# A change to a kernel

A Trainium2 kernel in raw Bass. Each change is traced through the code before it is run; then its result is given, and at the end why.

## The inputs

From the reference program:

~~~python
kernel_name = 'mk_gnn_ffn_d1_gnn_r32_6dbdd2'
~~~

The reference program's inputs, by name, type and shape:

~~~text
x: float32 [625, 512]
src: int32 [20000]
dst: int32 [20000]
edge_attr_8: float32 [20000, 8]
edge_attr_8_n2: float32 [20000, 8]
L0_gnn_Wqkv: float32 [512, 1536]
L0_gnn_bqkv: float32 [1536]
L0_gnn_Wo: float32 [512, 512]
L0_gnn_bo: float32 [512]
L0_gnn_ln1_g: float32 [512]
L0_gnn_ln1_b: float32 [512]
L0_gnn_W1: float32 [512, 2048]
L0_gnn_b1: float32 [2048]
L0_gnn_W2: float32 [2048, 512]
L0_gnn_b2: float32 [512]
L0_gnn_ln2_g: float32 [512]
L0_gnn_ln2_b: float32 [512]
L0_ffn_gate_w: float32 [8, 512]
L0_ffn_biases: float32 [8]
L0_ffn_w1: float32 [8, 512, 1024]
L0_ffn_w3: float32 [8, 512, 1024]
L0_ffn_w2: float32 [8, 1024, 512]
L0_ffn_sw1: float32 [512, 1024]
L0_ffn_sw3: float32 [512, 1024]
L0_ffn_sw2: float32 [1024, 512]
~~~

## The kernel

This version passes the check below. Parts that the changes do not touch are left out, as marked.

~~~python
from contextlib import ExitStack
import concourse.bass as bass
from concourse import mybir
P = 128
F32 = mybir.dt.float32
I32 = mybir.dt.int32
U32 = mybir.dt.uint32
F32R = mybir.dt.float32r
ALU = mybir.AluOpType
ACT = mybir.ActivationFunctionType
AX = mybir.AxisListType
N = 625
D = 512
DC = D // P
H = 8
DH = D // H
NE = 20000
FF = 4 * D
HID = 1024
HC = HID // P
EX = 8
NT = -(-N // P)
NP = NT * P
HALF = NP // 2
LAST = N - (NT - 1) * P
# ... lines 26 to 28 left out
BPT = P // BN
CT = 5
CHUNK = CT * P
EP, EJ = 125, NE // 125
# ... lines 33 to 35 left out
STAGES = 6
UW = 256
UM = UW // P
UNITS = HID // UW
SLOT = 4096
CB = 2
CAP = CB * P
# ... lines 43 to 48 left out
def program(nc, x, src, dst, edge_attr_8, edge_attr_8_n2, Wqkv, bqkv, Wo, bo, ln1_g, ln1_b, W1, b1, W2, b2,
            ln2_g, ln2_b, gate_w, biases, w1, w3, w2, sw1, sw3, sw2, out):
    with ExitStack() as ctx:
        def sb(name, shape, dt=F32):
            return ctx.enter_context(nc.sbuf_tensor(name, shape, dt))
        semaphores = {}
        def sem(name):
            if name not in semaphores:
                semaphores[name] = ctx.enter_context(nc.semaphore(name))
            return semaphores[name]
        w_hi = sb("weights_hi", [P, 4 * SLOT])
        xs = sb("xs", [P, NT, D])
        hT = sb("hT", [P, DC, NP])
        vs = sb("vs", [P, NT, D])
        iota_n = sb("iota_n", [P, NP])
        ident = sb("ident", [P, P])
        ones = sb("ones", [P, P])
        below = sb("below", [P, P])
        small = sb("small", [P, 64])
        gate_sb = sb("gate", [P, 80])
        tab_f = sb("tab_f", [1, 3 * NB + 1])
        tab = sb("tab", [1, 2 * NB + 1], I32)
        most = sb("most", [1, 1], I32)
        psum = [ctx.enter_context(nc.psum_tensor(f"ps{i}", [P, 512], F32)) for i in range(8)]
        logits_d = nc.dram_tensor("logits_scratch", [NB, H, BN, NP], F32, kind="Internal").ap()
        rec_d = nc.dram_tensor("record_scratch", [NE + CHUNK, REC], F32, kind="Internal").ap()
        rows_d = nc.dram_tensor("slot_rows", [EX * CAP, D], F32, kind="Internal").ap()
        y_d = nc.dram_tensor("slot_results", [EX * CAP, D], F32, kind="Internal").ap()
        w_in = [sem(f"w_in{i}") for i in range(2)]
        def memory(stage, name, shape):
            return stage.enter_context(nc.sbuf_tensor(name, shape, F32))
        def two_slots(stage, name, n=2 * SLOT):
            return (memory(stage, f"weights_lo_{name}", [P, n]), memory(stage, f"work_{name}", [P, 12 * NP]))
        def all_slots(w_lo):
            return [w[:, i * SLOT:(i + 1) * SLOT] for w, n in ((w_lo, 2), (w_hi, 4)) for i in range(n)]
        with ExitStack() as graph_layer:
            wo = memory(graph_layer, "wo", [P, DC, D])
            with ExitStack() as attention_part:
                big = memory(attention_part, "big", [P, 16, NP])
                with ExitStack() as stage:
                    w_lo, work = two_slots(stage, "before", DC * 3 * D + 4 * EJ + D)
                    projections(nc, sem, src, dst, edge_attr_8, edge_attr_8_n2, x, Wqkv, bqkv, Wo, W1, W2, ln1_g, ln1_b,
                                rec_d, rows_d, logits_d, wo, w_lo, w_hi, big, xs, hT, vs, work, small, tab_f, tab,
                                iota_n, ident, ones, below, psum)
                attention(nc, sem, rec_d, logits_d, big, hT, vs, iota_n, ident, ones, tab, small, psum)
                attention_any(nc, sem, rec_d, logits_d, big, hT, vs, iota_n, ident, ones, tab, small, psum)
# ... lines 95 to 103 stand in the diff
        with ExitStack() as stage:
            big = memory(stage, "big_all", [P, 16, NP])
            w_lo, work = two_slots(stage, "all")
            experts_all(nc, sem, w_in, w1, w3, w2, out, all_slots(w_lo), big, xs, hT, work, gate_sb, most, psum)
class Order:
    def __init__(self, eng, sem, base=0):
        self.eng, self.sem, self.base, self.n = eng, sem, base, 0
    def done(self, ins):
        ins.then_inc(self.sem, 1)
        self.n += 1
    def wait(self):
        self.eng.wait_ge(self.sem, self.base + self.n)
    def link(self, ins):
        self.done(ins)
        self.wait()
def projections(nc, sem, src, dst, edge_attr_8, edge_attr_8_n2, x, Wqkv, bqkv, Wo, W1, W2, ln1_g, ln1_b, rec_d,
                rows_d, logits_d, wo, w_lo, w_hi, big, xs, hT, vs, work, small, tab_f, tab, iota_n, ident, ones, below, psum):
    free = big.rearrange("p a n -> p (a n)")[0:EP, 8 * NP:16 * NP]
    ints = free[:, 0:2 * EJ].bitcast(I32).rearrange("p (a j) -> p a j", a=2)
    blk_i = free[:, 2 * EJ:3 * EJ].bitcast(I32)
    blk = free[:, 3 * EJ:4 * EJ]
    near = free[:, 4 * EJ:(4 + H) * EJ]
    path = free[:, (4 + H) * EJ:(4 + 2 * H) * EJ]
    rec = free[:, (4 + 2 * H) * EJ:(4 + 2 * H + REC) * EJ].rearrange("p (j c) -> p j c", c=REC)
    eq = w_hi[0:EP, 0:EJ * NB].rearrange("p (j b) -> p j b", b=NB)
    pos = w_hi[0:EP, EJ * NB:2 * EJ * NB].rearrange("p (j b) -> p j b", b=NB)
    rest_lo = w_lo[:, DC * 3 * D:]
    e_up = rest_lo[0:EP, 0:EJ]
    e_down = rest_lo[0:EP, EJ:2 * EJ]
    ends = rest_lo[0:EP, 2 * EJ:2 * EJ + 2 * NB]
    pad = rest_lo[:, 3 * EJ:3 * EJ + CT * REC]
    zeros = rest_lo[:, 4 * EJ:4 * EJ + D]
    ends_t = small[0:2 * NB, 60:61]
    loaded, consts, edge_own, edge_turned, stored, tabled, poolown, eq_used = map(
# ... lines 138 to 140 left out
    w1 = w_hi[:, 0:DC * FF].rearrange("p (c n) -> p c n", c=DC)
    w2 = w_hi[:, 2 * SLOT:2 * SLOT + DC * FF].rearrange("p (c n) -> p c n", n=D)
# ... lines 143 to 146 left out
    stage = [work[:, (6 + i) * NP:(7 + i) * NP] for i in range(STAGES)]
# ... lines 148 to 155 left out
    (x_in, vec_in, wqkv_in, later_in, zeroed, own, stds, rows, turned, moved, qk_ps, qk_sb, v_ps, v_sb, s_ps, s_act,
     s_dve, bqk_ready) = map(sem, (
# ... lines 158 to 161 left out
    scale = float(D) ** -0.5
    with nc.Block() as block:
        @block.sync
        def _(sp):
            full, rest = node_tiles(x)
            sp.wait_ge(zeroed, 1)
            sp.dma_start(xs[:, 0:NT - 1, :], full).then_inc(x_in, 16)
            sp.dma_start(xs[0:LAST, NT - 1, :], rest).then_inc(x_in, 16)
# ... lines 170 to 174 left out
            sp.dma_start(bqk_row, bqkv[0:2 * D].rearrange("(m p) -> m p", p=P)).then_inc(vec_in, 16)
            for to, vec in ((g1, ln1_g), (s1, ln1_b), (bv, bqkv[2 * D:3 * D])):
                sp.dma_start(to, vec.rearrange("(a n) -> a n", a=1).broadcast_to([P, D])).then_inc(vec_in, 16)
# ... lines 178 to 180 left out
            sp.dma_start(rows_d.rearrange("(a p) n -> p a n", p=P),
                         zeros.unsqueeze(1).broadcast_to([P, EX * CB, D])).then_inc(stored, 16)
# ... lines 183 to 186 left out
            sp.dma_start(w1, W1.rearrange("(c p) n -> p c n", p=P)).then_inc(later_in, 16)
            sp.dma_start(w2, W2.rearrange("(c p) n -> p c n", p=P)).then_inc(later_in, 16)
            for i, (h, t) in enumerate(pairs):
                done = s_act if i % 2 == 0 else s_dve
                sp.wait_ge(done, i // 2 + 1)
                sp.dma_start(logits_d[t * BPT:(t + 1) * BPT, h, :, :].rearrange("b l s -> b l s"),
                             stage[i % STAGES]).then_inc(s_out[i % STAGES], 16)
# ... lines 194 to 198 left out
        def _(pool):
            exact = dict(allow_small_or_imprecise_dtypes=True)
            pool.memset(xs[:, NT - 1, :], 0.0).then_inc(zeroed, 1)
            pool.memset(ident[:, :], 0.0).then_inc(poolown, 1)
            pool.memset(pad, 0.0).then_inc(poolown, 1)
            pool.memset(below[:, :], 1.0).then_inc(poolown, 1)
# ... lines 205 to 207 left out
            pool.iota(iota_n[:, :], [[1, NP]], base=0, channel_multiplier=0, **exact).then_inc(consts, 1)
            pool.iota(e_up, [[1, EJ]], base=1, channel_multiplier=EJ, **exact).then_inc(consts, 1)
            pool.iota(e_down, [[-1, EJ]], base=NE, channel_multiplier=-EJ, **exact).then_inc(consts, 1)
            pool.memset(ones[:, :], 1.0).then_inc(consts, 1)
# ... lines 212 to 216 left out
        def _(dve):
            o = Order(dve, own)
            dve.memset(eps, EPS).then_inc(own, 1)
# ... lines 220 to 282 left out
        def _(act):
# ... lines 284 to 305 left out
        def _(pe):
# ... lines 307 to 355 left out
        def sb(name, shape, dt=F32):
            t = stage.enter_context(nc.sbuf_tensor(name, shape, dt))
            return t[(slice(None),) * len(shape)]
        X = [sb(f"biases{i}", [P, CT, P]) for i in range(2)]
        R = sb("bias_exp", [P, CT, P])
        Rhi, Rlo = ([sb(f"bias_exp_{name}{i}", [P, CT, P], F32R) for i in range(2)] for name in ("hi", "lo"))
        onehot = [sb(f"onehot{i}", [P, CT, NP], F32R) for i in range(2)]
        S = [sb(f"logits{i}", [P, NP]) for i in range(2)]
# ... lines 364 to 372 left out
def attention_blocks(nc, sem, rec_d, logits_d, big, hT, vs, iota_n, ident, ones, tab, small, psum,
# ... lines 374 to 390 left out
    half = BPT // 2
    with nc.Block() as block:
        @block.sync
        def _(sp):
# ... lines 395 to 427 left out
        def _(pool):
            longest = pool.value_load(tab[0:1, 2 * NB:2 * NB + 1], min_val=-NE, max_val=NE)
            with pool.If(longest < CHUNK + 1):
# ... lines 431 to 433 left out
                def biases(b, k, came):
# ... lines 435 to 475 left out
        def _(dve):
            longest = dve.value_load(tab[0:1, 2 * NB:2 * NB + 1], min_val=-NE, max_val=NE)
            with dve.If(longest < CHUNK + 1):
# ... lines 479 to 498 left out
                def weights(b, k):
                    lo, hi = psW[k % 2]
# ... lines 501 to 554 left out
        def _(act):
            longest = act.value_load(tab[0:1, 2 * NB:2 * NB + 1], min_val=-NE, max_val=NE)
            with act.If(longest < CHUNK + 1):
# ... lines 558 to 566 left out
                def logs(b, k):
                    wait_past(act, w_ready, b + 1)
                    wait_past(act, inv_ready, b)
                    lo, hi = psW[k % 2]
# ... lines 571 to 578 left out
                def keep(b, k, used):
                    wait_past(act, p_turned, b + 1)
                    wait_past(act, o_ready, used)
                    lo = psP[0][:, :].rearrange("s (t h d) -> s t h d", t=4, h=H)
# ... lines 583 to 607 left out
        def _(pe):
            longest = pe.value_load(tab[0:1, 2 * NB:2 * NB + 1], min_val=-NE, max_val=NE)
            with pe.If(longest < CHUNK + 1):
# ... lines 611 to 617 left out
                def sums(b, k, part):
                    lo, hi = psW[k % 2]
# ... lines 620 to 631 left out
                def turn(b):
                    wait_past(pe, p_ready, b + 1)
                    wait_past(pe, pt_ready, b)
                    for t in range(NT):
                        to = psP[t // 4][:, (t % 4) * P:(t % 4 + 1) * P]
# ... lines 637 to 671 left out
def feed_forward(nc, sem, x, bo, ln2_g, ln2_b, b1, b2, wo, w_hi, xs, hT, vs, work, small, ident, psum):
    with ExitStack() as stage:
        def sb(name, shape, dt=F32R):
            t = stage.enter_context(nc.sbuf_tensor(name, shape, dt))
            return t[(slice(None),) * len(shape)]
        parts = ("hi", "lo")
        rows_T = [sb(f"ff_rows_{part}", [P, DC, NP]) for part in parts]
        w1s = [[sb(f"ff_w1_{part}{i}", [P, DC, P]) for part in parts] for i in range(2)]
        w2s = [[sb(f"ff_w2_{part}{i}", [P, D]) for part in parts] for i in range(4)]
        hid = [[sb(f"ff_hidden_{part}{i}", [P, NP]) for part in parts] for i in range(2)]
        h32 = [sb(f"ff_hidden{i}", [P, NP], F32) for i in range(2)]
        feed_forward_units(nc, sem, x, bo, ln2_g, ln2_b, b1, b2, wo, w_hi, xs, hT, vs, work, small, ident, psum,
                           rows_T, w1s, w2s, hid, h32)
def feed_forward_units(nc, sem, x, bo, ln2_g, ln2_b, b1, b2, wo, w_hi, xs, hT, vs, work, small, ident, psum,
                       rows_T, w1s, w2s, hid, h32):
    w1 = w_hi[:, 0:DC * FF].rearrange("p (c n) -> p c n", c=DC)
    w2 = w_hi[:, 2 * SLOT:2 * SLOT + DC * FF].rearrange("p (c n) -> p c n", n=D)
# ... lines 689 to 699 left out
    up_bank = psum[NT:8]
    (vec_in, x_in, zeroed, own, stds, rows, turned, moved, rows_lo, o_ps, b1_turned, b1_ready, split_hi, split_lo, u_ps,
     u_sb, h_hi, h_lo, y_ps, y_sb, eps_set) = map(sem, (
         "ff_vec_in", "ff_x_in", "ff_zeroed", "ff_own", "ff_stds", "ff_rows", "ff_turned", "ff_moved", "ff_rows_lo",
         "o_ps", "b1_turned", "b1_ready", "ff_split_hi", "ff_split_lo", "u_ps", "u_sb", "ff_h_hi", "ff_h_lo", "y_ps",
         "y_sb", "ff_eps"))
    with nc.Block() as block:
        @block.sync
        def _(sp):
# ... lines 709 to 716 left out
        def _(pool):
            pool.memset(xin[:, NT - 1, :], 0.0).then_inc(zeroed, 1)
        @block.vector
        def _(dve):
            def weights_lo(m):
                dve.wait_ge(split_hi, 2 * m + 1)
                dve.tensor_tensor(w1s[m % 2][1], w1[:, :, m * P:(m + 1) * P], w1s[m % 2][0], ALU.subtract)\
                   .then_inc(split_lo, 1)
                dve.wait_ge(split_hi, 2 * m + 2)
                dve.tensor_tensor(w2s[m % 4][1], w2[:, m, :], w2s[m % 4][0], ALU.subtract).then_inc(split_lo, 1)
# ... lines 727 to 729 left out
            dve.wait_ge(vec_in, 80)
# ... lines 731 to 736 left out
            dve.wait_ge(stds, 1)
            o.link(dve.reciprocal(rstd, std))
            def low_rows(t):
                dve.wait_ge(moved, t + 1)
                dve.tensor_tensor(rows_T[1][:, :, t * P:(t + 1) * P],
                                  psum[2 + t % 2][:, :].rearrange("p (c n) -> p c n", c=DC),
                                  rows_T[0][:, :, t * P:(t + 1) * P], ALU.subtract).then_inc(rows_lo, 1)
            for t in range(NT):
                r = hrow[t % 2]
                if t >= 2:
                    dve.wait_ge(turned, t - 1)
                o.link(dve.tensor_scalar(r, xs[:, t, :], mv[:, t, 0:1], rstd[:, t:t + 1], ALU.subtract, ALU.mult))
                o.link(dve.tensor_tensor(r, r, g2, ALU.mult))
                dve.tensor_tensor(r, r, s2, ALU.add).then_inc(rows, 1)
# ... lines 751 to 755 left out
            for m in range(MC):
                if m + 1 < MC:
                    weights_lo(m + 1)
                dve.wait_ge(h_hi, m + 1)
                dve.tensor_tensor(hid[m % 2][1], h32[m % 2], hid[m % 2][0], ALU.subtract).then_inc(h_lo, 1)
# ... lines 761 to 765 left out
            for t in range(NT):
                dve.wait_ge(y_ps, t + 1)
                dve.tensor_tensor(xs[:, t, :], xs[:, t, :], psum[t][:, :], ALU.add).then_inc(y_sb, 1)
        @block.scalar
        def _(act):
            def weights_hi(m):
                if m >= 2:
                    act.wait_ge(u_ps, 2 * (m - 1))
                act.activation(w1s[m % 2][0], w1[:, :, m * P:(m + 1) * P], ACT.Copy).then_inc(split_hi, 1)
                act.activation(w2s[m % 4][0], w2[:, m, :], ACT.Copy).then_inc(split_hi, 1)
            weights_hi(0)
            act.wait_ge(eps_set, 1)
            act.wait_ge(own, 4 * NT)
            act.activation(std, mv[:, :, 1], ACT.Sqrt, bias=eps).then_inc(stds, 1)
            for t in range(NT):
                act.wait_ge(turned, t + 1)
                act.activation(rows_T[0][:, :, t * P:(t + 1) * P],
                               psum[2 + t % 2][:, :].rearrange("p (c n) -> p c n", c=DC), ACT.Copy).then_inc(moved, 1)
            act.wait_ge(b1_ready, 1)
            for m in range(MC):
                if m + 1 < MC:
                    weights_hi(m + 1)
                for half in range(2):
                    i = 2 * m + half
                    act.wait_ge(u_ps, i + 1)
                    if m >= 2:
                        act.wait_ge(h_lo, m - 1)
# ... lines 793 to 795 left out
                act.activation(hid[m % 2][0], h32[m % 2], ACT.Copy).then_inc(h_hi, 1)
        @block.tensor
        def _(pe):
            passes = ((0, 0), (0, 1), (1, 0))
            for t in range(NT):
                if t >= 2:
                    pe.wait_ge(own, 4 * (t - 2) + 1)
# ... lines 803 to 805 left out
                last.then_inc(o_ps, 1)
            pe.wait_ge(vec_in, 80)
            pe.transpose(psum[7][:, 0:MC], b1_row, ident[0:MC, 0:MC]).then_inc(b1_turned, 1)
            for t in range(NT):
                pe.wait_ge(rows, t + 1)
                if t >= 2:
                    pe.wait_ge(rows_lo, t - 1)
                for c in range(DC):
                    last = pe.transpose(psum[2 + t % 2][:, c * P:(c + 1) * P], hrow[t % 2][:, c * P:(c + 1) * P],
                                        ident[:, :])
                last.then_inc(turned, 1)
            pe.wait_ge(rows_lo, NT)
            pe.wait_ge(b1_ready, 1)
            def down(m):
                pe.wait_ge(h_lo, m + 1)
                pe.wait_ge(split_lo, 2 * m + 2)
                for t in range(NT):
                    for i, (hp, wp) in enumerate(passes):
                        last = pe.matmul(psum[t][:, :], hid[m % 2][hp][:, t * P:(t + 1) * P], w2s[m % 4][wp],
                                         start=m == 0 and i == 0, stop=m == MC - 1 and i == 2)
                    if m == MC - 1:
                        last.then_inc(y_ps, 1)
            for m in range(MC):
                pe.wait_ge(split_lo, 2 * m + 1)
                for half in range(2):
                    k = 2 * m + half
                    if k >= 3:
                        pe.wait_ge(u_sb, k - 2)
                    for i, (wp, xp) in enumerate(passes):
                        for c in range(DC):
                            last = pe.matmul(up_bank[k % 3][:, 0:HALF], w1s[m % 2][wp][:, c, :],
                                             rows_T[xp][:, c, half * HALF:(half + 1) * HALF], start=i == 0 and c == 0,
                                             stop=i == 2 and c == DC - 1)
                    last.then_inc(u_ps, 1)
# ... lines 840 to 882 stand in the diff
        def _(pool):
            pool.wait_ge(slots_ready, 1)
            fullest = pool.value_load(most[0:1, 0:1], min_val=0, max_val=NP)
            with pool.If(fullest < CAP + 1):
                for t in range(NT):
                    n = P if t < NT - 1 else LAST
                    for k in range(2):
                        pool.indirect_dma_start(
                            out=rows_d, out_offset=bass.IndirectOffsetOnAxis(ap=slot_i[0:n, k, t:t + 1], axis=0),
                            in_=vs[0:n, t, :], in_offset=None).then_inc(scattered, 16)
                pool.wait_ge(scattered, 16 * 2 * NT)
        @block.vector
        def _(dve):
            o = Order(dve, own)
            for t in range(NT):
                o.done(dve.bn_stats(stats[:, t, :], xs[:, t, :]))
            o.wait()
            for t in range(NT):
                o.done(dve.bn_aggr(mv[:, t, :], stats[:, t, :]))
            dve.wait_ge(stds, 1)
            o.link(dve.reciprocal(rstd, std))
            for t in range(NT):
# ... lines 905 to 913 stand in the diff
                o.done(dve.max(topb[:, t, :], sbias[:, t, :]))
            o.wait()
            for t in range(NT):
                o.done(dve.max_index(idx[:, t, :], topb[:, t, :], sbias[:, t, :]))
# ... lines 918 to 953 stand in the diff
            o.link(dve.tensor_tensor(cum, cum, base, ALU.add))
            o.link(dve.tensor_tensor(cum, cum, first_slot.unsqueeze(1).broadcast_to([P, NT, EX]), ALU.add))
            for k, pick in enumerate((pick0, pick1)):
# ... lines 957 to 991 stand in the diff
                pe.wait_ge(rows, t + 1)
                if t >= 2:
                    pe.wait_ge(moved, t - 1)
                for c in range(DC):
# ... lines 996 to 1037 stand in the diff
                slot_i=gate_sb[:, 60:70].bitcast(I32).rearrange("p (k t) -> p k t", k=2))
def expert_parts(slots, s, a, b, c):
    return ((slots[s].rearrange("p (c n) -> p c n", c=DC), a.rearrange("(c p) n -> p c n", p=P)),
            (slots[s + 1].rearrange("p (c n) -> p c n", c=DC), b.rearrange("(c p) n -> p c n", p=P)),
            (slots[s + 2].rearrange("p (c n) -> p c n", n=D), c.rearrange("(c p) n -> p c n", p=P)))
def one_expert(w, e):
    return w[bass.ds(e, 1), :, :].rearrange("a k n -> (a k) n")
def experts_routed(nc, sem, w_in, w1, w3, w2, rows_d, y_d, out, slots, xs, hT, vs, gate_sb, most, ident, psum):
    with ExitStack() as stage:
        def sb(name, shape, dt=F32):
            t = stage.enter_context(nc.sbuf_tensor(name, shape, dt))
            return t[(slice(None),) * len(shape)]
        parts = ("hi", "lo")
        w1s, w3s = ([[sb(f"{w}_{part}{i}", [P, DC, UW], F32R) for part in parts] for i in range(2)]
                    for w in ("w1", "w3"))
        w2s = [[sb(f"w2_{part}{i}", [P, UM, D], F32R) for part in parts] for i in range(4)]
        xT = [[sb(f"xT_{part}{i}", [P, DC, CAP], F32R) for part in parts] for i in range(2)]
        hid = [[sb(f"hidden_{part}{i}", [P, UM, CAP], F32R) for part in parts] for i in range(2)]
        h32 = [sb(f"hidden{i}", [P, UM, CAP]) for i in range(2)]
        gated = [sb(f"gated{i}", [P, CAP]) for i in range(UM)]
        y_st = [sb(f"y_stage{i}", [P, D]) for i in range(CB)]
        routed_units(nc, sem, w_in, w1, w3, w2, rows_d, y_d, out, slots, xs, hT, vs, gate_sb, most, ident, psum,
                     w1s, w3s, w2s, xT, hid, h32, gated, y_st)
def routed_units(nc, sem, w_in, w1, w3, w2, rows_d, y_d, out, slots, xs, hT, vs, gate_sb, most, ident, psum,
                 w1s, w3s, w2s, xT, hid, h32, gated, y_st):
    names = gate_views(gate_sb)
    prob, slot_i = names["prob"], names["slot_i"]
    got = (hT.rearrange("p c n -> p (c n)").rearrange("p (t n) -> p t n", t=NT), vs)
    xrow = [vs[:, 2 * k:2 * k + CB, :] for k in range(2)]
    raw1, raw3, raw2 = (p[0] for p in expert_parts(slots, 3, w1[0], w3[0], w2[0]))
    raw = [(raw1[:, :, u * UW:(u + 1) * UW], raw3[:, :, u * UW:(u + 1) * UW], raw2[:, u * UM:(u + 1) * UM, :])
           for u in range(UNITS)]
    (x_turned, x_hi, x_lo, w_hi_ready, w_lo_ready, a_ps, a_sb, b_sb, h_hi, h_lo, y_ps, y_sb, sums,
     stored) = map(sem, (
# ... lines 1072 to 1074 left out
    raw_in = [sem(f"raw_in{i}") for i in range(UNITS)]
# ... lines 1076 to 1078 left out
    def wait_raw(eng, e, u):
        if isinstance(e, int) and e == 0:
            eng.wait_ge(w_in[0], 48)
        else:
            eng.wait_ge(raw_in[u], e * 48)
    with nc.Block() as block:
        @block.sync
        def _(sp):
            fullest = sp.value_load(most[0:1, 0:1], min_val=0, max_val=NP)
            with sp.If(fullest < CAP + 1):
# ... lines 1089 to 1095 left out
                def expert(e, k, last):
                    next_e, x_first = number(e + 1), number((e + 2) * CAP)
                    split = [number((e * UNITS + u) * 3 + 3) for u in range(UNITS)]
# ... lines 1099 to 1103 left out
                    for u in range(UNITS):
                        if not (last and k == 1):
                            wait_past(sp, w_lo_ready, split[u])
                            for to, frm in zip(raw[u], (
# ... lines 1108 to 1111 left out
                                sp.dma_start(to, frm).then_inc(raw_in[u], 16)
                        if u == 2 and not (isinstance(e, int) and e == 0):
                            for blk in range(CB):
                                wait_past(sp, y_sb, y_made[blk])
# ... lines 1116 to 1125 left out
                for blk in range(CB):
                    sp.wait_ge(y_sb, (EX - 1) * CB + (blk + 1))
                    store((EX - 1) * CAP + blk * P, blk)
                for t in range(NT):
                    n = P if t < NT - 1 else LAST
                    sp.wait_ge(sums, 2 * t + 2)
                    sp.dma_start(out[t * P:t * P + n, :], xs[0:n, t, :]).then_inc(stored, 16)
                sp.wait_ge(stored, 16 * NT)
        @block.gpsimd
        def _(pool):
            fullest = pool.value_load(most[0:1, 0:1], min_val=0, max_val=NP)
            with pool.If(fullest < CAP + 1):
                for blk in range(CB):
                    pool.wait_ge(y_out[blk], 16 * EX)
# ... lines 1140 to 1147 left out
        def _(dve):
            fullest = dve.value_load(most[0:1, 0:1], min_val=0, max_val=NP)
            with dve.If(fullest < CAP + 1):
                def weights_lo(v, u, n):
                    to = ((w1s, w3s)[n][u % 2] if n < 2 else w2s[u])
                    wait_past(dve, w_hi_ready, v * 3 + (n + 1))
                    dve.tensor_tensor(to[1], raw[u][n], to[0], ALU.subtract).then_inc(w_lo_ready, 1)
                def rows_lo(e, k):
# ... lines 1156 to 1161 left out
                def hidden(v, u, m):
                    wait_past(dve, a_sb, v * UM + (m + 1))
                    wait_past(dve, a_ps, v * UM + (m + 1))
                    wait_past(dve, h_lo, v - 1)
                    dve.tensor_tensor(h32[u % 2][:, m, :], gated[m], psum[2 * m + 1][:, 0:CAP], ALU.mult)\
                       .then_inc(b_sb, 1)
# ... lines 1168 to 1208 left out
        def _(act):
            fullest = act.value_load(most[0:1, 0:1], min_val=0, max_val=NP)
            with act.If(fullest < CAP + 1):
                def weights_hi(v, e, u, n):
                    to = ((w1s, w3s)[n][u % 2] if n < 2 else w2s[u])
                    if n == 0:
                        wait_raw(act, e, u)
                        wait_past(act, a_ps, (v - 1) * UM)
                    act.activation(to[0], raw[u][n], ACT.Copy).then_inc(w_hi_ready, 1)
                def rows_hi(e, k):
# ... lines 1219 to 1250 left out
        def _(pe):
            fullest = pe.value_load(most[0:1, 0:1], min_val=0, max_val=NP)
            with pe.If(fullest < CAP + 1):
                passes = ((0, 0), (0, 1), (1, 0))
# ... lines 1255 to 1262 left out
                def up(v, e, k, u):
                    if u == 0:
                        wait_past(pe, x_lo, e + 1)
                    for m in range(UM):
                        wait_past(pe, b_sb, v * UM + (m + 1 - UM))
                        for n, w in enumerate((w1s, w3s)):
                            if m == 0:
                                wait_past(pe, w_lo_ready, v * 3 + (n + 1))
                            for i, (wp, xp) in enumerate(passes):
                                for c in range(DC):
                                    last = pe.matmul(psum[2 * m + n][:, 0:CAP], w[u % 2][wp][:, c, m * P:(m + 1) * P],
                                                     xT[k][xp][:, c, :], start=i == 0 and c == 0,
                                                     stop=i == 2 and c == DC - 1)
                        last.then_inc(a_ps, 1)
                def down(v, e, u):
                    wait_past(pe, h_lo, v + 1)
                    wait_past(pe, w_lo_ready, v * 3 + 3)
                    for blk in range(CB):
                        if u == 0:
                            wait_past(pe, y_sb, e * CB + (blk + 1 - CB))
                        for m in range(UM):
                            for i, (hp, wp) in enumerate(passes):
                                last = pe.matmul(psum[4 + blk][:, :], hid[u % 2][hp][:, m, blk * P:(blk + 1) * P],
                                                 w2s[u][wp][:, m, :], start=u == 0 and m == 0 and i == 0,
                                                 stop=u == UNITS - 1 and m == UM - 1 and i == 2)
                        if u == UNITS - 1:
                            last.then_inc(y_ps, 1)
# ... lines 1290 to 1307 left out
def experts_all(nc, sem, w_in, w1, w3, w2, out, slots, big, xs, hT, work, gate_sb, most, psum):
    gates = gate_views(gate_sb)["gates"]
    gated = [work[:, 6 * D + i * HALF:6 * D + (i + 1) * HALF] for i in range(2)]
    (a_ps, a_sb, b_sb, y_ps, y_sb, stored) = map(sem, (
        "re_a_ps", "re_a_sb", "re_b_sb", "re_y_ps", "re_y_sb", "re_stored"))
    with nc.Block() as block:
        @block.sync
        def _(sp):
# ... lines 1316 to 1334 left out
        def _(dve):
# ... lines 1336 to 1357 left out
        def _(act):
# ... lines 1359 to 1371 left out
        def _(pe):
# ... lines 1373 to 1401 left out
        def sb(name, shape):
            t = stage.enter_context(nc.sbuf_tensor(name, shape, F32))
            return t[(slice(None),) * len(shape)]
# ... lines 1405 to 1409 left out
def attention_chunks(nc, sem, rec_d, logits_d, big, hT, vs, iota_n, ident, ones, tab, small, psum,
# ... lines 1411 to 1416 left out
    lo, hi = psum[1], psum[2]
# ... lines 1418 to 1427 left out
    with nc.Block() as block:
        @block.sync
        def _(sp):
# ... lines 1431 to 1447 left out
        def _(pool):
# ... lines 1449 to 1473 left out
        def _(dve):
# ... lines 1475 to 1526 left out
        def _(act):
# ... lines 1528 to 1560 left out
        def _(pe):
            longest = pe.value_load(tab[0:1, 2 * NB:2 * NB + 1], min_val=-NE, max_val=NE)
            with pe.If(longest > CHUNK):
# ... lines 1564 to 1566 left out
                with pe.Fori(0, NT) as j:
                    with pe.Fori(0, BPT) as k:
# ... lines 1569 to 1590 left out
                        for t in range(NT):
                            to = psP[t // 4][:, (t % 4) * P:(t % 4 + 1) * P]
# ... lines 1593 to 1621 left out
~~~

## The check

Each version is built for the chip and then run in the instruction-level simulator with its race detector on. The run must end, and the outputs must be finite and agree with the reference within bounds. A version can fail by a data race, a semaphore race, a deadlock, NaN or inf, wrong values, a read of memory that it has not written, or a refusal by the build. The simulator fills memory that was never written with NaN and refuses most reads of bytes that still belong to an earlier tile.

## Change 1, to the kernel above

~~~diff
--- before.py
+++ after.py
@@ -95,9 +95,8 @@
             work = memory(graph_layer, "work_ff", [P, 12 * NP])
             feed_forward(nc, sem, x, bo, ln2_g, ln2_b, b1, b2, wo, w_hi, xs, hT, vs, work, small, ident, psum)
         with ExitStack() as stage:
-            big = memory(stage, "big_shared", [P, 16, NP])
-            w_lo, work = two_slots(stage, "after")
-            routing(nc, sem, w_in, gate_w, biases, w1, w3, w2, sw1, sw3, sw2, rows_d, all_slots(w_lo), big, xs, hT,
+            w_lo, work = memory(stage, "weights_lo_shared", [P, 2 * SLOT]), memory(stage, "gate_work", [P, 1300])
+            routing(nc, sem, w_in, gate_w, biases, w1, w3, w2, sw1, sw3, sw2, rows_d, all_slots(w_lo), xs, hT,
                     vs, work, gate_sb, iota_n, below, ones, most, small, ident, psum)
         experts_routed(nc, sem, w_in, w1, w3, w2, rows_d, y_d, out, all_slots(w_hi), xs, hT, vs, gate_sb, most, ident,
                        psum)
@@ -840,43 +839,69 @@
                 if m:
                     down(m - 1)
             down(MC - 1)
-def routing(nc, sem, w_in, gate_w, biases, w1, w3, w2, sw1, sw3, sw2, rows_d, slots, big, xs, hT, vs, work, gate_sb, iota_n,
+def routing(nc, sem, w_in, gate_w, biases, w1, w3, w2, sw1, sw3, sw2, rows_d, slots, xs, hT, vs, work, gate_sb, iota_n,
             below, ones, most, small, ident, psum):
-    hidden_T = big[:, 0:HC, :]
-    gate_row = work[0:EX, 2 * D:3 * D]
-    bias_r = work[:, 3 * D:3 * D + EX]
-    gate_t = work[:, 3 * D + 8:3 * D + 8 + DC * EX].rearrange("p (c e) -> p c e", c=DC)
+    with ExitStack() as stage:
+        def sb(name, shape, dt=F32R):
+            t = stage.enter_context(nc.sbuf_tensor(name, shape, dt))
+            return t[(slice(None),) * len(shape)]
+        parts = ("hi", "lo")
+        rows_T = [sb(f"sh_rows_{part}", [P, DC, NP]) for part in parts]
+        w1s, w3s = ([[sb(f"sh_{w}_{part}{i}", [P, DC, P]) for part in parts] for i in range(2)] for w in ("w1", "w3"))
+        w2s = [[sb(f"sh_w2_{part}{i}", [P, D]) for part in parts] for i in range(4)]
+        hid = [[sb(f"sh_hidden_{part}{i}", [P, NP]) for part in parts] for i in range(2)]
+        h32 = [sb(f"sh_hidden{i}", [P, NP], F32) for i in range(2)]
+        gated = [sb(f"sh_gated{i}", [P, HALF], F32) for i in range(2)]
+        routing_units(nc, sem, w_in, gate_w, biases, w1, w3, w2, sw1, sw3, sw2, rows_d, slots, xs, hT, vs, work,
+                      gate_sb, iota_n, below, ones, most, small, ident, psum, rows_T, w1s, w3s, w2s, hid, h32, gated)
+def routing_units(nc, sem, w_in, gate_w, biases, w1, w3, w2, sw1, sw3, sw2, rows_d, slots, xs, hT, vs, work, gate_sb,
+                  iota_n, below, ones, most, small, ident, psum, rows_T, w1s, w3s, w2s, hid, h32, gated):
+    gate_row = work[0:EX, 0:D]
+    bias_r = work[:, D:D + EX]
+    gate_t = work[:, D + 8:D + 8 + DC * EX].rearrange("p (c e) -> p c e", c=DC)
     names = gate_views(gate_sb)
     gates, prob, slot_i = names["gates"], names["prob"], names["slot_i"]
     sc, sbias, top, topb, pick0, pick1, cum, tot, base, picked = (
-        work[:, 4 * D + 200 + 40 * i:4 * D + 240 + 40 * i].rearrange("p (t e) -> p t e", t=NT) for i in range(10))
-    idx = work[:, 4 * D + 600:4 * D + 640].bitcast(U32).rearrange("p (t e) -> p t e", t=NT)
-    idx_f = work[:, 4 * D + 640:4 * D + 680].rearrange("p (t e) -> p t e", t=NT)
-    psums = work[:, 4 * D + 680:4 * D + 685]
-    first_slot = work[:, 4 * D + 688:4 * D + 696]
-    slot_f = work[:, 4 * D + 700:4 * D + 710].rearrange("p (k t) -> p k t", k=2)
-    count = work[:, 4 * D + 712:4 * D + 720]
-    most_f = work[:, 4 * D + 720:4 * D + 721]
-    weighed = work[:, 4 * D + 740:4 * D + 780].rearrange("p (t e) -> p t e", t=NT)
-    gated = [work[:, 6 * D + i * HALF:6 * D + (i + 1) * HALF] for i in range(2)]
+        work[:, D + 40 + 40 * i:D + 80 + 40 * i].rearrange("p (t e) -> p t e", t=NT) for i in range(10))
+    idx = work[:, D + 600:D + 640].bitcast(U32).rearrange("p (t e) -> p t e", t=NT)
+    idx_f = work[:, D + 640:D + 680].rearrange("p (t e) -> p t e", t=NT)
+    psums = work[:, D + 680:D + 685]
+    first_slot = work[:, D + 688:D + 696]
+    slot_f = work[:, D + 700:D + 710].rearrange("p (k t) -> p k t", k=2)
+    count = work[:, D + 712:D + 720]
+    most_f = work[:, D + 720:D + 721]
+    weighed = work[:, D + 740:D + 780].rearrange("p (t e) -> p t e", t=NT)
     eps = small[:, 0:1]
     std = small[:, 10:15]
     rstd = small[:, 15:20]
     mv = small[:, 20:30].rearrange("p (t c) -> p t c", c=2)
     stats = small[:, 30:60].rearrange("p (t c) -> p t c", c=6)
-    (vec_in, own, stds, rows, turned, moved, gate_turned, sc_ps, best, exp_out, a_ps, a_sb, b_sb, y_ps, y_sb, sh_in,
+    (vec_in, own, stds, rows, turned, moved, gate_turned, sc_ps, best, exp_out, a_ps, a_sb, b_sb, y_ps, y_sb,
      picks_ready, cum_ps, slots_ready, scattered) = map(sem, (
          "ro_vec_in", "ro_own", "ro_stds", "ro_rows", "ro_turned", "ro_moved", "gate_turned", "sc_ps", "best",
-         "ro_exp_out", "sh_a_ps", "sh_a_sb", "sh_b_sb", "sh_y_ps", "sh_y_sb", "sh_in", "picks_ready", "cum_ps",
+         "ro_exp_out", "sh_a_ps", "sh_a_sb", "sh_b_sb", "sh_y_ps", "sh_y_sb", "picks_ready", "cum_ps",
          "slots_ready", "scattered"))
-    sh1, sh3, sh2 = (p[0] for p in expert_parts(slots, 0, sw1, sw3, sw2))
+    shared_in = [sem(f"shared_in{i}") for i in range(UNITS)]
+    rows_hi, rows_lo, split_hi, split_lo, h_hi, h_lo = map(sem, ("sh_rows_hi", "sh_rows_lo", "sh_split_hi",
+                                                                 "sh_split_lo", "sh_h_hi", "sh_h_lo"))
+    shared = expert_parts(slots, 0, sw1, sw3, sw2)
+    def unit(n, a, m):
+        return a[:, m, :] if n == 2 else a[:, :, m * P:(m + 1) * P]
+    def split(n, m):
+        return w2s[m % 4] if n == 2 else (w1s, w3s)[n][m % 2]
+    up_bank = psum[NT:8]
+    gate_ps, score_ps = psum[7][:, HALF:HALF + DC * EX], psum[6][:, HALF:HALF + NT * EX]
+    cum_bank, tot_bank = psum[6][:, HALF + NT * EX:HALF + 2 * NT * EX], psum[7][:, HALF + NT * EX:HALF + 2 * NT * EX]
     with nc.Block() as block:
         @block.sync
         def _(sp):
             sp.dma_start(gate_row, gate_w).then_inc(vec_in, 16)
             sp.dma_start(bias_r, biases.rearrange("(a n) -> a n", a=1).broadcast_to([P, EX])).then_inc(vec_in, 16)
-            for to, frm in expert_parts(slots, 0, sw1, sw3, sw2):
-                sp.dma_start(to, frm).then_inc(sh_in, 16)
+            for u in range(UNITS):
+                for n, (to, frm) in enumerate(shared):
+                    cut = (slice(None), slice(u * UM, (u + 1) * UM)) if n == 2 else \
+                        (slice(None), slice(None), slice(u * UW, (u + 1) * UW))
+                    sp.dma_start(to[cut], frm[cut]).then_inc(shared_in[u], 16)
             for to, frm in expert_parts(slots, 3, w1[0], w3[0], w2[0]):
                 sp.dma_start(to, frm).then_inc(w_in[0], 16)
         @block.gpsimd
@@ -905,9 +930,37 @@
                 dve.tensor_scalar(vs[:, t, :], xs[:, t, :], mv[:, t, 0:1], rstd[:, t:t + 1], ALU.subtract,
                                   ALU.mult).then_inc(rows, 1)
             dve.wait_ge(gate_turned, 1)
-            o.link(dve.tensor_copy(gate_t, psum[7][:, 0:DC * EX].rearrange("p (c e) -> p c e", c=DC)))
+            o.link(dve.tensor_copy(gate_t, gate_ps.rearrange("p (c e) -> p c e", c=DC)))
+            for t in range(NT):
+                dve.wait_ge(rows_hi, t + 1)
+                cut = slice(t * P, (t + 1) * P)
+                dve.tensor_tensor(rows_T[1][:, :, cut], hT[:, :, cut], rows_T[0][:, :, cut], ALU.subtract)\
+                   .then_inc(rows_lo, 1)
+            def weights_lo(m, n):
+                dve.wait_ge(split_hi, 3 * m + n + 1)
+                dve.tensor_tensor(split(n, m)[1], unit(n, shared[n][0], m), split(n, m)[0], ALU.subtract)\
+                   .then_inc(split_lo, 1)
+            def hidden(m, half):
+                i = 2 * m + half
+                dve.wait_ge(a_sb, i + 1)
+                dve.wait_ge(a_ps, 2 * i + 2)
+                if m >= 2:
+                    dve.wait_ge(h_lo, m - 1)
+                dve.tensor_tensor(h32[m % 2][:, half * HALF:(half + 1) * HALF], gated[i % 2],
+                                  up_bank[(2 * i + 1) % 3][:, 0:HALF], ALU.mult).then_inc(b_sb, 1)
+            def chunk(m):
+                for n in range(3):
+                    if m + 1 < HC:
+                        weights_lo(m + 1, n)
+                    if n < 2:
+                        hidden(m, n)
+                dve.wait_ge(h_hi, m + 1)
+                dve.tensor_tensor(hid[m % 2][1], h32[m % 2], hid[m % 2][0], ALU.subtract).then_inc(h_lo, 1)
+            for n in range(3):
+                weights_lo(0, n)
+            chunk(0)
             dve.wait_ge(sc_ps, 1)
-            o.link(dve.tensor_copy(sc, psum[6][:, 0:NT * EX].rearrange("p (t e) -> p t e", t=NT)))
+            o.link(dve.tensor_copy(sc, score_ps.rearrange("p (t e) -> p t e", t=NT)))
             o.link(dve.tensor_tensor(sbias, sc, bias_r.unsqueeze(1).broadcast_to([P, NT, EX]), ALU.add))
             for t in range(NT):
                 o.done(dve.max(top[:, t, :], sc[:, t, :]))
@@ -918,36 +971,29 @@
             o.wait()
             dve.tensor_copy(idx_f, idx).then_inc(best, 1)
             dve.wait_ge(best, 1)
-            def hidden(i):
-                m, half = i // 2, i % 2
-                dve.wait_ge(a_sb, i + 1)
-                dve.wait_ge(a_ps, i + 1)
-                dve.tensor_tensor(hidden_T[:, m, half * HALF:(half + 1) * HALF], gated[i % 2],
-                                  psum[2 * (i % 2) + 1][:, 0:HALF], ALU.mult).then_inc(b_sb, 1)
-            hidden(0)
-            hidden(1)
+            chunk(1)
             for k, pick in enumerate((pick0, pick1)):
                 o.done(dve.tensor_tensor(pick, iota_n[:, 0:EX].unsqueeze(1).broadcast_to([P, NT, EX]),
                                          idx_f[:, :, k:k + 1].broadcast_to([P, NT, EX]), ALU.is_equal))
             o.wait()
             dve.tensor_tensor(picked, pick0, pick1, ALU.add).then_inc(picks_ready, 1)
             dve.wait_ge(picks_ready, 1)
-            hidden(2)
+            chunk(2)
             dve.wait_ge(exp_out, 1)
             o.link(dve.tensor_scalar(prob, prob, 1.0, None, ALU.add))
             o.link(dve.reciprocal(prob, prob))
             o.link(dve.tensor_reduce(psums, prob, AX.X, ALU.add))
             o.link(dve.reciprocal(psums, psums))
             o.link(dve.tensor_tensor(prob, prob, psums.unsqueeze(2).broadcast_to([P, NT, 2]), ALU.mult))
-            hidden(3)
+            chunk(3)
             dve.wait_ge(cum_ps, 1)
             o.done(dve.memset(base[:, 0, :], 0.0))
             o.done(dve.tensor_scalar(first_slot, iota_n[:, 0:EX], float(CAP), None, ALU.mult))
-            o.done(dve.tensor_copy(cum, psum[6][:, 0:NT * EX].rearrange("p (t e) -> p t e", t=NT)))
-            o.link(dve.tensor_copy(tot, psum[7][:, 0:NT * EX].rearrange("p (t e) -> p t e", t=NT)))
+            o.done(dve.tensor_copy(cum, cum_bank.rearrange("p (t e) -> p t e", t=NT)))
+            o.link(dve.tensor_copy(tot, tot_bank.rearrange("p (t e) -> p t e", t=NT)))
             for t in range(1, NT):
                 o.link(dve.tensor_tensor(base[:, t, :], base[:, t - 1, :], tot[:, t - 1, :], ALU.add))
-            hidden(4)
+            chunk(4)
             o.link(dve.tensor_tensor(count, base[:, NT - 1, :], tot[:, NT - 1, :], ALU.add))
             o.link(dve.tensor_reduce(most_f, count, AX.X, ALU.max))
             o.done(dve.tensor_copy(most[0:1, 0:1], most_f[0:1, :]))
@@ -957,35 +1003,54 @@
                 o.link(dve.tensor_tensor(weighed, pick, cum, ALU.mult))
                 o.link(dve.tensor_reduce(slot_f[:, k, :], weighed, AX.X, ALU.add))
             dve.tensor_copy(slot_i, slot_f).then_inc(slots_ready, 1)
-            hidden(5)
+            chunk(5)
             o.link(dve.tensor_tensor(weighed, pick0, prob[:, :, 0:1].broadcast_to([P, NT, EX]), ALU.mult))
             o.link(dve.tensor_tensor(gates, pick1, prob[:, :, 1:2].broadcast_to([P, NT, EX]), ALU.mult))
             o.done(dve.tensor_tensor(gates, gates, weighed, ALU.add))
-            for i in range(6, 2 * HC):
-                hidden(i)
+            chunk(6)
+            chunk(7)
             for t in range(NT):
                 dve.wait_ge(y_ps, t + 1)
-                dve.tensor_tensor(xs[:, t, :], xs[:, t, :], psum[4 + t % 2][:, :], ALU.add).then_inc(y_sb, 1)
+                dve.tensor_tensor(xs[:, t, :], xs[:, t, :], psum[t][:, :], ALU.add).then_inc(y_sb, 1)
         @block.scalar
         def _(act):
             act.wait_ge(own, 2 * NT)
             act.activation(std, mv[:, :, 1], ACT.Sqrt, bias=eps).then_inc(stds, 1)
             for t in range(NT):
+                cut = slice(t * P, (t + 1) * P)
                 act.wait_ge(turned, t + 1)
-                act.activation(hT[:, :, t * P:(t + 1) * P], psum[2 + t % 2][:, :].rearrange("p (c n) -> p c n", c=DC),
+                act.activation(hT[:, :, cut], psum[2 + t % 2][:, :].rearrange("p (c n) -> p c n", c=DC),
                                ACT.Copy).then_inc(moved, 1)
-            act.wait_ge(best, 1)
-            act.activation(prob, top[:, :, 0:2], ACT.Exp, scale=-1.0).then_inc(exp_out, 1)
-            for i in range(2 * HC):
-                act.wait_ge(a_ps, i + 1)
-                if i >= 2:
-                    act.wait_ge(b_sb, i - 1)
-                act.activation(gated[i % 2], psum[2 * (i % 2)][:, 0:HALF], ACT.Silu).then_inc(a_sb, 1)
+                act.wait_ge(moved, t + 1)
+                act.activation(rows_T[0][:, :, cut], hT[:, :, cut], ACT.Copy).then_inc(rows_hi, 1)
+            def weights_hi(m, n):
+                if n == 0:
+                    act.wait_ge(shared_in[m // UM], 48)
+                    if m >= 2:
+                        act.wait_ge(a_ps, 4 * (m - 1))
+                act.activation(split(n, m)[0], unit(n, shared[n][0], m), ACT.Copy).then_inc(split_hi, 1)
+            for n in range(3):
+                weights_hi(0, n)
+            for m in range(HC):
+                for n in range(3):
+                    if m + 1 < HC:
+                        weights_hi(m + 1, n)
+                    if n < 2:
+                        i = 2 * m + n
+                        act.wait_ge(a_ps, 2 * i + 1)
+                        if i >= 2:
+                            act.wait_ge(b_sb, i - 1)
+                        act.activation(gated[i % 2], up_bank[2 * i % 3][:, 0:HALF], ACT.Silu).then_inc(a_sb, 1)
+                act.wait_ge(b_sb, 2 * m + 2)
+                act.activation(hid[m % 2][0], h32[m % 2], ACT.Copy).then_inc(h_hi, 1)
+                if m == 1:
+                    act.wait_ge(best, 1)
+                    act.activation(prob, top[:, :, 0:2], ACT.Exp, scale=-1.0).then_inc(exp_out, 1)
         @block.tensor
         def _(pe):
             pe.wait_ge(vec_in, 32)
             for c in range(DC):
-                last = pe.transpose(psum[7][:, c * EX:(c + 1) * EX], gate_row[:, c * P:(c + 1) * P],
+                last = pe.transpose(gate_ps[:, c * EX:(c + 1) * EX], gate_row[:, c * P:(c + 1) * P],
                                     ident[0:EX, 0:EX])
             last.then_inc(gate_turned, 1)
             for t in range(NT):
@@ -996,42 +1061,50 @@
                     last = pe.transpose(psum[2 + t % 2][:, c * P:(c + 1) * P], vs[:, t, c * P:(c + 1) * P],
                                         ident[:, :])
                 last.then_inc(turned, 1)
-            pe.wait_ge(moved, NT)
+            passes = ((0, 0), (0, 1), (1, 0))
+            pe.wait_ge(rows_lo, NT)
+            def up(m):
+                for half in range(2):
+                    for n in range(2):
+                        k = 4 * m + 2 * half + n
+                        if k >= 3:
+                            pe.wait_ge(b_sb if (k - 3) % 2 else a_sb, (k - 3) // 2 + 1)
+                        if half == 0:
+                            pe.wait_ge(split_lo, 3 * m + n + 1)
+                        for i, (wp, xp) in enumerate(passes):
+                            for c in range(DC):
+                                last = pe.matmul(up_bank[k % 3][:, 0:HALF], split(n, m)[wp][:, c, :],
+                                                 rows_T[xp][:, c, half * HALF:(half + 1) * HALF],
+                                                 start=i == 0 and c == 0, stop=i == 2 and c == DC - 1)
+                        last.then_inc(a_ps, 1)
+            def down(m):
+                pe.wait_ge(h_lo, m + 1)
+                pe.wait_ge(split_lo, 3 * m + 3)
+                for t in range(NT):
+                    for i, (hp, wp) in enumerate(passes):
+                        last = pe.matmul(psum[t][:, :], hid[m % 2][hp][:, t * P:(t + 1) * P], split(2, m)[wp],
+                                         start=m == 0 and i == 0, stop=m == HC - 1 and i == 2)
+                    if m == HC - 1:
+                        last.then_inc(y_ps, 1)
+            up(0)
             pe.wait_ge(own, 2 * NT + 2)
             for t in range(NT):
                 for c in range(DC):
-                    last = pe.matmul(psum[6][:, t * EX:(t + 1) * EX], hT[:, c, t * P:(t + 1) * P], gate_t[:, c, :],
+                    last = pe.matmul(score_ps[:, t * EX:(t + 1) * EX], hT[:, c, t * P:(t + 1) * P], gate_t[:, c, :],
                                      start=c == 0, stop=c == DC - 1)
             last.then_inc(sc_ps, 1)
-            pe.wait_ge(sh_in, 48)
-            def hidden(i):
-                m, half = i // 2, i % 2
-                if i >= 2:
-                    pe.wait_ge(b_sb, i - 1)
-                for w, bank in ((sh1, 2 * (i % 2)), (sh3, 2 * (i % 2) + 1)):
-                    for c in range(DC):
-                        last = pe.matmul(psum[bank][:, 0:HALF], w[:, c, m * P:(m + 1) * P],
-                                         hT[:, c, half * HALF:(half + 1) * HALF], start=c == 0, stop=c == DC - 1)
-                last.then_inc(a_ps, 1)
-            for i in range(4):
-                hidden(i)
-            pe.wait_ge(picks_ready, 1)
-            for lhs, bank in ((below, 6), (ones, 7)):
-                for t in range(NT):
-                    n = P if t < NT - 1 else LAST
-                    last = pe.matmul(psum[bank][:, t * EX:(t + 1) * EX], lhs[0:n, :], picked[0:n, t, :], start=True,
-                                     stop=True)
-            last.then_inc(cum_ps, 1)
-            for i in range(4, 2 * HC):
-                hidden(i)
-            pe.wait_ge(b_sb, 2 * HC)
-            for t in range(NT):
-                if t >= 2:
-                    pe.wait_ge(y_sb, t - 1)
-                for m in range(HC):
-                    last = pe.matmul(psum[4 + t % 2][:, :], hidden_T[:, m, t * P:(t + 1) * P], sh2[:, m, :],
-                                     start=m == 0, stop=m == HC - 1)
-                last.then_inc(y_ps, 1)
+            for m in range(1, HC):
+                up(m)
+                down(m - 1)
+                if m == 2:
+                    pe.wait_ge(picks_ready, 1)
+                    for lhs, bank in ((below, cum_bank), (ones, tot_bank)):
+                        for t in range(NT):
+                            n = P if t < NT - 1 else LAST
+                            last = pe.matmul(bank[:, t * EX:(t + 1) * EX], lhs[0:n, :], picked[0:n, t, :], start=True,
+                                             stop=True)
+                    last.then_inc(cum_ps, 1)
+            down(HC - 1)
 def gate_views(gate_sb):
     return dict(gates=gate_sb[:, 0:NT * EX].rearrange("p (t e) -> p t e", t=NT),
                 prob=gate_sb[:, 40:50].rearrange("p (t k) -> p t k", t=NT),
~~~

### Trace

1. Hunks in order.
- Caller: `big_shared` goes, `work` shrinks to `gate_work` [P, 1300], `w_lo` is renamed.
- `routing` gains F32R split tiles (`rows_T`, `w1s`, `w3s`, `w2s`, `hid`) plus `h32` and `gated`. The `work` views move to base D. `shared_in[0..3]` replaces `sh_in`, and six semaphores are added. Small PSUM results go to columns 320 and up of banks 6 and 7; `up_bank` is banks 5 to 7.
- Sync: twelve cut DMAs of the shared weights.
- Vector: `rows_lo`, `weights_lo`, `hidden`, `chunk(0..7)` between the gate steps; y now comes from `psum[t]`.
- Scalar: `rows_hi`, `weights_hi`, Silu, and `hid` hi; Exp moves after m=1.
- Tensor: `up`, `down`, three passes; scores after `up(0)`, counts after `down(1)`.

2. Space, since the stage is large. NT=5, NP=640, HALF=320.
- Permanent tiles: 65536 (`w_hi`) + 3*10240 + 2560 + 3*512 + 256 + 320 = 100928 bytes, plus the tables. NB is on an omitted line. `ends_t = small[0:2 * NB, ...]` caps NB at 64, so the tables are at most 772+516+4 = 1292.
- New stage: 32768 + 5200 + 20480 (`rows_T`) + 16384 (`w1s`,`w3s`) + 16384 (`w2s`) + 10240 (`hid`) + 5120 (`h32`) + 2560 (`gated`) = 109136.
- The total is at most 211356, below the about 208 KiB the Trainium skill's SBUF page leaves after descriptor scratch. The unchanged projection stage needs 8192+40960+29184+30720 = 109056, only 80 less. Space closes.

3. Do the `work` views overlap? `gate_row` takes 0:512, `bias_r` 512:520, `gate_t` 520:552, the ten tiles 552:952, `idx` 1112:1152, `idx_f` 1152:1192, `psums` 1192:1197, `first_slot` 1200:1208, `slot_f` 1212:1222, `count` 1224:1232, `most_f` 1232:1233, `weighed` 1252:1292. All are disjoint and inside 1300.

4. Weight arrival. Each `shared_in[u]` gets three DMAs, 48 in all, and only `wait_ge(shared_in[m // UM], 48)` reads it, so no partial total passes. Units m=0,1 lie in u=0 and m=6,7 in u=3; the column and row cuts agree. Vector reads the raw unit only after `split_hi`, which follows that wait.

5. Row preparation. Act writes `hT`, waits `moved`, then writes `rows_T[0]`. Vector waits `rows_hi` t+1 and writes `rows_T[1]`. PE waits `rows_lo` 5. The gate copy out of bank 7 is linked on `own` (value 12) before the `rows_lo` work, so bank 7 is free for `up`. Banks 2 and 3 have been read by then and can serve y.

6. Overwriting of splits. `weights_hi(2,0)` waits `a_ps` 4, meaning `up(0)` is finished, before reusing `w1s[0]` and `w3s[0]`. For `w2s`, m=4 waits `a_ps` 12, so `up(2)` is done; PE issued `down(0)` before it, and the TensorE page says matmuls complete in program order. At m=7, `a_ps` 24 means `up(5)`, after `down(3)`. `hid[m%2][0]` waits `b_sb` 2m+2, which needs `up(m)`, later than `down(m-2)`. `h32` waits `h_lo` m-1. `gated` waits `b_sb` i-1. All close.

7. The three-bank rotation.
- `up(0)`: k=0 bank 5, k=1 bank 6, k=2 bank 7, k=3 bank 5 after `a_sb` 1.
- `up(1)`: k=4 bank 6 after `b_sb` 1; k=5 bank 7 after `a_sb` 2; k=6 bank 5 after `b_sb` 2.
- Last: k=31 waits `a_sb` 15, since k-3=28.

For k=2i the reader is Act i; for k=2i+1 it is Vector i. The up columns 0:320 are therefore handed over correctly.

8. Can the engines lock up? PE reaches the scores with only `a_sb` 1 beyond the splits, so Vector's `sc_ps` wait is met after `chunk(0)`. Act's `best` wait at m=1 is met before Vector's `chunk(2)`. `picks_ready` precedes `chunk(2)`; PE waits for it after `down(1)`, which needs `h_lo` 2 from `chunk(1)`. `cum_ps` is incremented before `up(3)`, and Vector waits for it after `chunk(3)`. At the tail `down(7)` needs `h_lo` 8 from `chunk(7)`. No cycle.

9. Accumulation bits. Does a score group's `start` in bank 6 harm an up group? It clears bits for the whole bank, not data. Each up group has reached its `stop` before the scores begin, and k=4 starts after them. The y groups own banks 0 to 4 alone. Values survive; the shared columns 0:320, 320:360 and 360:400 are disjoint. Operands are legal: F32R pairs in split matmuls, fp32 pairs in scores and counts.

10. Bank sharing between engines remains. The PSUM page says two engines touching one bank and quadrant at once collide even at disjoint columns, with bad reads. After `last.then_inc(sc_ps, 1)` PE goes to `up(1)`: k=4 writes `up_bank[1]` = bank 6 after `b_sb` 1 and `split_lo` 4. Vector meanwhile does `dve.wait_ge(sc_ps, 1)` and `tensor_copy(sc, score_ps...)`, a read of bank 6 columns 320:360. Does anything hold k=4 until that copy ends? `b_sb` 1 came from `hidden(0,0)`, earlier in `chunk(0)`; `split_lo` 4 came earlier still. Neither waits for the copy. The pair is unordered.

11. Is an overlap likely in time? Before the copy, Vector must finish `hidden(0,1)`, `weights_lo(1,2)` and the `h_hi` exchange, while PE runs k=3, twenty small score matmuls, then twelve 320-column matmuls of k=4. The copy can fall inside k=4. The reverse case also exists: scores write bank 6 while `hidden(0,0)` may still read k=1, since k=3 waited only on `a_sb` 1.

12. The same shape recurs with counts. `cum_bank` and `tot_bank` are read after `chunk(3)`, and k=16 (bank 6, `b_sb` 7), k=17 (bank 7, `a_sb` 8) and k=19 (bank 6, `a_sb` 9) are not held for those copies. PE's count writes into bank 7 also have no wait on `hidden(2,1)` reading k=11 there.

13. Weighing. Space, counts, splits and queue order close, and byte-wise every handover is sound. The standing fault is bank-wise: the score copy from bank 6 against the k=4 matmuls is met first, and the count copies follow. It depends on detection by bank and on timing, so a pass stays possible. The forecast is a PSUM bank conflict at the score read.

Verdict before the run: it fails with a data race (chance of passing: 45 in 100).

### Result

The version failed with a data race.

~~~text
PsumBankConflict: PSUM bank conflict (core 0): PE WRITE(ps6) and the earlier DVE READ(ps6) both use PSUM bank 6, partitions 0-31, and nothing orders them: the earlier instruction is DVE instruction #884 and engine PE is only synchronized with DVE instructions through #881.
Prior Instruction I-6185 : DVE TensorTensor wait:S[sh_a_ps]>=2 out=[dt.float32@sh_hidden0_set:[[640, 128], [1, 320]]] in=[dt.float32@sh_gated0_set:[[320, 128], [1, 320]], dt.float32@ps6_set:[[512, 128], [1, 320]]] op=AluOpType.mult  update:S[sh_b_sb]++1
Current Instruction I-6600 :  PE Matmult wait:S[ro_own]>=12 out=[dt.float32@ps6_set+320:[[512, 128], [1, 8]]] in=[dt.float32@gate_work_set+520:[[1300, 128], [1, 8]], dt.float32@hT_set:[[2560, 128], [1, 128]]] start_tensor_calc=True stop_tensor_calc=False tile_size=(128, 128) tile_position=(0, 0) 
~~~

## Trying a fix

Step 11's reverse case: I-6185, DVE #884, is `hidden(0, 0)` reading `ps6`; I-6600 is the first score matmul. Its `ro_own>=12` reaches DVE only through #881, so `b_sb` 1 is missing. Steps 10 and 12 give the other missing waits: `own` 13, `b_sb` 6 and `own` 40.

~~~diff
--- before.py
+++ after.py
@@ -1089,4 +1089,5 @@
             up(0)
             pe.wait_ge(own, 2 * NT + 2)
+            pe.wait_ge(b_sb, 1)
             for t in range(NT):
                 for c in range(DC):
@@ -1094,9 +1095,13 @@
                                      start=c == 0, stop=c == DC - 1)
             last.then_inc(sc_ps, 1)
+            pe.wait_ge(own, 2 * NT + 3)
             for m in range(1, HC):
+                if m == 4:
+                    pe.wait_ge(own, 5 * NT + 15)
                 up(m)
                 down(m - 1)
                 if m == 2:
                     pe.wait_ge(picks_ready, 1)
+                    pe.wait_ge(b_sb, 6)
                     for lhs, bank in ((below, cum_bank), (ones, tot_bank)):
                         for t in range(NT):
~~~

Scores now follow the k=1 read, k=4 follows the score copy, counts follow the k=10 and k=11 reads, and `up(4)` follows both count copies. Each awaited Vector step needs only matmuls already issued, so no cycle forms. `own` counts 13 at the score copy and 40 at the `tot` copy: 14, 24, 29, 31, 36, then four more. A miscount or an unrelated hidden fault remains the risk; the closed bank pairs weigh towards a pass. Chance of passing: 84 in 100.

The patched version passed the check.

The run confirms that the four waits together pass; none was tested alone, and the patched version was not run on a chip. The patch cures the fault. It gives up the overlap of k=4 with the score copy, and of `up(4)` with the count copies. Scores in `psum[0]`, unused in this block until `down(0)`, could spare the first, but `down(0)` would then need a wait for the score copy, since its `h_lo` 1 comes before that copy; this was not run. "Its `ro_own>=12` reaches DVE only through #881" misassigns the number: `own` 12 ends at the gate copy, and #881 is likely `weights_lo(0, 1)`, reached through `split_lo`.

## Why change 1 failed

The deciding rule is that two engines need an order between them for one bank and the same partitions, whatever the columns. It is in the message and in the Trainium skill's PSUM page. Before the change the scores also used bank 6, but the up results stayed in banks 0 to 3 and the y results in 4 and 5, so the small results had banks 6 and 7 to themselves.

A chip can be harmed too: that page measures PSUM_COLLISION and wrong reads even at disjoint columns when accesses coincide. Whether these coincide was not run.

The trace in hindsight. The verdict was right, but the place forecast was not. Step 11 names the message's pair, though only as a reverse case. Step 13 is false in "the score copy from bank 6 against the k=4 matmuls is met first": PE issues the scores before k=4, and the report is the score write against `hidden(0, 0)`. So its forecast of a conflict "at the score read" named the wrong access. Its "on timing" is not what the message states either: the message reports that nothing orders the two instructions.

The k=4 pair (step 10) and the count pairs (step 12) hold by the code, but no run shows them. Step 12 omits Act's Silu of k=10 in bank 6, also unawaited by the count matmuls. The patched version orders all of these; its wait for `b_sb` 6 covers k=10 as well, since Vector waits for `a_sb` 6 before it reads k=11.

To carry over. When small PSUM results move into spare columns of banks that another stage rotates through, list every engine still reading each bank and find a wait for it before the new write, and likewise before the next write after the new read; disjoint columns on the same partitions do not separate engines.
